# A change to a kernel

A Trainium2 kernel in Tile for eight cores. Each change is traced through the code before it is run; then its result is given, and at the end why.

## The inputs

From the reference program:

~~~python
kernel_name = 'mk_audio_tower_d1_tok_audfeat2048_r4_d5baf7'
~~~

The reference program's inputs, by name, type and shape, before any split over the cores:

~~~text
x: bfloat16 [8, 750, 320]
L0_tok_ln_pre_g: bfloat16 [640]
L0_tok_ln_pre_b: bfloat16 [640]
L0_tok_router_w: bfloat16 [8, 640]
L0_tok_router_b: bfloat16 [8]
L0_tok_shared_w12: bfloat16 [256, 640]
L0_tok_shared_w3: bfloat16 [512, 128]
L0_tok_experts_w12: bfloat16 [8, 256, 640]
L0_tok_experts_w3: bfloat16 [8, 512, 128]
L0_tok_ln_post_g: bfloat16 [512]
L0_tok_ln_post_b: bfloat16 [512]
L0_attn_Wq: bfloat16 [2048, 512]
L0_attn_bq: bfloat16 [2048]
L0_attn_Wk: bfloat16 [512, 512]
L0_attn_bk: bfloat16 [512]
L0_attn_Wv: bfloat16 [512, 512]
L0_attn_bv: bfloat16 [512]
L0_attn_Wo: bfloat16 [512, 2048]
L0_ffn_gate_w: bfloat16 [8, 512]
L0_ffn_w_gate: bfloat16 [8, 512, 352]
L0_ffn_w_up: bfloat16 [8, 512, 352]
L0_ffn_w_down: bfloat16 [8, 352, 512]
L0_ffn_shgate_w: bfloat16 [512]
L0_ffn_shw_gate: bfloat16 [512, 704]
L0_ffn_shw_up: bfloat16 [512, 704]
L0_ffn_shw_down: bfloat16 [704, 512]
~~~

## The kernel

This version passes the check below. Parts that the changes do not touch are left out, as marked.

~~~python
from concourse import libnrt, mybir
import concourse.bass as bass
from concourse.masks import make_identity
BF = mybir.dt.bfloat16
F32 = mybir.dt.float32
F16 = mybir.dt.float16
ACT = mybir.ActivationFunctionType
ALU = mybir.AluOpType
AX = mybir.AxisListType
T = 375
NT = [128, 128, 119]
E = 8
HF = 352
HS = 704
CAP = 128
REG = 384
NS = E * REG
EP = 5
PC = E - EP
ND = EP * REG
def input_shard_spec():
    return {"x": (("core_a", "core_b", "hbm"), None, None)}
def kernel(tc, ins, outs):
# ... lines 24 to 26 left out
    with tc.sbuf_pool(name="w", bufs=1) as wp, tc.sbuf_pool(name="c", bufs=1) as cp, \
            tc.sbuf_pool(name="s", bufs=2) as sp, tc.psum_pool(name="ps", bufs=1) as psp, \
            tc.tile_pool(name="dram", bufs=1, space=bass.MemoryType.DRAM) as dp:
        def bank(tag, bufs, shape, dt):
            t = psp.tile([128, 512 if dt == F32 else 1024], dt, name=tag, tag=tag, bufs=bufs)
            f = 1
            for v in shape[1:]:
                f *= v
            t = t[0:shape[0], 0:f]
            return t.rearrange("p (a b) -> p a b", a=shape[1]) if len(shape) == 3 else t
        def mm(shape, dt=F32):
            return bank("mm", 4, shape, dt)
        def acct(shape, dt=F32):
            return bank("acc", 3, shape, dt)
        def sm(shape, dt=F32):
            return bank("sm", 1, shape, dt)
        aw = tc.alloc_tile_pool(name="aw", bufs=1)
        tp = tc.alloc_tile_pool(name="tok", bufs=1)
        def after(inst, dep):
            tc.add_manual_dep(inst.ins, dep.ins.name, mybir.DependencyInfo(mybir.DependencyClass.Sync, mybir.DependencyReason.DATA),
                              reason="order")
        def order(inst, dep):
            tc.add_manual_dep(inst.ins, dep.ins.name, mybir.DependencyInfo(mybir.DependencyClass.NoSync, mybir.DependencyReason.SCHED_ONLY),
                              reason="order")
        pid = nc.partition_id()
        idb = cp.tile([128, 128], BF, name="idb")
        make_identity(nc, idb[:])
        idh = cp.tile([128, 128], F16, name="idh")
        make_identity(nc, idh[:])
        mhalf = cp.tile([128, 1], F32, name="mhalf")
        nc.vector.memset(mhalf[:], -0.5)
        ones = cp.tile([128, 128], BF, name="ones")
        nc.vector.memset(ones[:], 1.0)
        dum = cp.tile([128, 1], F32, name="dum")
        nc.scalar.activation(out=dum[:], in_=mhalf[:], func=ACT.Silu)
        pwm = bank("sm", 1, [128, 512], F32)
        def warm_up(c, w, dep=None):
            for v in range(c):
                m_ = (nc.tensor.matmul(pwm[:, 0:w * 128], lhsT=ones[:], rhs=ones[:].unsqueeze(1).to_broadcast([128, w, 128]), start=True, stop=True))
                if dep is not None and v == 0:
                    after(m_, dep)
        warm_up(12, 4)
        xt = tp.tile([128, 3, 640], BF, name="xt")
# ... lines 70 to 74 left out
        rows = cp.tile([10, 128], BF, name="rows")
        rowb = cp.tile([16, 128], BF, name="rowb")
        rw = cp.tile([8, 640], BF, name="rw")
        rb_bc = cp.tile([128, 8], BF, name="rb_bc")
        gw = cp.tile([9, 512], BF, name="gw")
        pg = cp.tile([128, 512], BF, name="pg")
        pb = cp.tile([128, 512], BF, name="pb")
        bk = cp.tile([128, 512], BF, name="bk")
        bvb = cp.tile([128, 512], BF, name="bvb")
# ... lines 84 to 86 left out
        w12T = tp.tile([128, 5, 9 * 256], BF, name="w12T")
        w3T = tp.tile([128, 1, 9 * 512], BF, name="w3T")
        wkT = aw.tile([128, 4, 512], BF, name="wkT")
        wvT = aw.tile([128, 4, 512], BF, name="wvT")
        wqT = aw.tile([128, 4, 2048], BF, name="wqT")
        woT = aw.tile([128, 16, 512], BF, name="woT")
        wgf = wp.tile([128, 4 * E * HF + 32], BF, name="wg")
        wuf = wp.tile([128, 4 * E * HF + 32], BF, name="wu")
        nc.vector.memset(wgf[:, 4 * E * HF:], 0.0)
        nc.vector.memset(wuf[:, 4 * E * HF:], 0.0)
        wg = wgf[:, 0:4 * E * HF].rearrange("p (k e h) -> p k e h", k=4, e=E)
        wu = wuf[:, 0:4 * E * HF].rearrange("p (k e h) -> p k e h", k=4, e=E)
        swg = wp.tile([128, 4, 768], BF, name="swg")
        swu = wp.tile([128, 4, 640], BF, name="swu")
        swd = wp.tile([128, 6, 512], BF, name="swd")
        nc.sync.dma_start_transpose(out=w12T[:, :, 2048:2304], in_=ins["L0_tok_shared_w12"][:, :])
        xT = tp.tile([128, 5, 384], BF, name="xT", tag="xa")
# ... lines 104 to 127 left out
        def load_gu(v):
            k = v // 2
            wt, nm = ((wg, "L0_ffn_w_gate"), (wu, "L0_ffn_w_up"))[v % 2]
            return nc.sync.dma_start(out=wt[:, k, :, :], in_=ins[nm][:, k * 128:(k + 1) * 128, :].rearrange("e p h -> p e h"))
        last_stat = [None, None]
        def stats(src_chunks, n, eps, dep=None):
            st = sp.tile([128, len(src_chunks), 6], F32, name="st", bufs=3)
            for c, a in enumerate(src_chunks):
                bs = nc.vector.bn_stats(out=st[:n, c, :], in_=a)
                if dep is not None:
                    after(bs, dep)
            mv = sp.tile([128, 2], F32, name="mv", bufs=3)
            nc.vector.bn_aggr(out=mv[:n, :], in_=st[:n])
            rs = sp.tile([128, 1], F32, name="rs", bufs=3)
            last_stat[0] = nc.vector.tensor_scalar_add(rs[:n], mv[:n, 1:2], eps)
            last_stat[1] = nc.gpsimd.tensor_tensor(out=rs[:n], in0=rs[:n], in1=mhalf[:n], op=ALU.pow)
            return mv, rs
        def normalize(dst, src, mv, rs, n):
            return nc.vector.tensor_scalar(out=dst, in0=src, scalar1=mv[:n, 0:1], scalar2=rs[:n, 0:1],
                                           op0=ALU.subtract, op1=ALU.mult)
        def normalize_act(dst, src, mv, rs, n):
            nm = sp.tile([128, 1], F32, name="nm", bufs=3)
            nc.gpsimd.tensor_scalar(out=nm[:n], in0=mv[:n, 0:1], scalar1=rs[:n, 0:1], scalar2=-1.0, op0=ALU.mult, op1=ALU.mult)
            nc.scalar.activation(out=dst, in_=src, func=ACT.Identity, scale=rs[:n, 0:1], bias=nm[:n, 0:1])
        colv = cp.tile([128, 10], F32, name="colv")
        bq1 = cp.tile([128, 16], F32, name="bq1")
        nbq = cp.tile([128, 16], F32, name="nbq")
        bqc = cp.tile([128, 16], F32, name="bqc")
        rwT = cp.tile([128, 5, 8], BF, name="rwT")
        gwT = cp.tile([128, 4, 9], BF, name="gwT")
        nxT = tp.tile([128, 5, 384], F16, name="nxT")
        n16 = cp.tile([128, 3, 640], F16, name="n16", tag="hn")
        combT = cp.tile([16, 384], F16, name="combT")
        ln = cp.tile([128, 3, 512], F16, name="ln")
        sel = cp.tile([16, 8, 128], BF, name="sel")
        c1 = cp.tile([128, 8], F32, name="c1")
        c0 = cp.tile([128, 8], F32, name="c0")
        prs = cp.tile([128, 4, 32], F32, name="prs")
        mvs, rss = [], []
        def pre_ln(i, dep=None):
            mv, rs = stats([xt[:, i, 0:320], xt[:, i, 320:640]], 128, 1e-6, dep)
            mvs.append(mv)
            rss.append(rs)
            return normalize(n16[:, i, :], xt[:, i, :], mv, rs, 128)
        pre_ln(0)
        norm1 = pre_ln(1)
        tri = cp.tile([128, 128], BF, name="tri")
        nc.gpsimd.affine_select(out=tri[:], in_=ones[:], compare_op=ALU.is_gt, fill=0.0, base=0,
                                pattern=[[1, 128]], channel_multiplier=-1)
        iota8 = cp.tile([128, 8], F32, name="iota8")
        nc.gpsimd.iota(iota8[:], pattern=[[1, 8]], base=0, channel_multiplier=0, allow_small_or_imprecise_dtypes=True)
        xg = dp.tile([NS, 512], F16, name="xg")
        yd = dp.tile([ND, 512], BF, name="yd")
        p = mm([128, 10], BF)
        nc.tensor.transpose(p[:], rows[:], idb[0:10, 0:10])
        nc.scalar.copy(colv[:], p[:])
        p = mm([128, 5, 8], BF)
        for k in range(5):
            nc.tensor.transpose(p[:, k, :], rw[:, k * 128:(k + 1) * 128], idb[0:8, 0:8])
        nc.scalar.copy(rwT[:], p[:])
        rgb = cp.tile([128, 2, 5, 8], F32, name="rgb")
        rg = cp.tile([128, 5, 32], BF, name="rg")
        for v in range(2):
            nc.gpsimd.tensor_tensor(out=rgb[:, v], in0=rwT[:], in1=colv[:, v * 5:v * 5 + 5].unsqueeze(2).to_broadcast([128, 5, 8]), op=ALU.mult)
            nc.gpsimd.tensor_copy(rg[:, :, v * 16:v * 16 + 8], rgb[:, v])
            last_rg = nc.gpsimd.tensor_tensor(out=rg[:, :, v * 16 + 8:v * 16 + 16], in0=rgb[:, v], in1=rg[:, :, v * 16:v * 16 + 8], op=ALU.subtract)
        id2 = cp.tile([16, 8], BF, name="id2")
        after(nc.gpsimd.tensor_tensor(out=id2[:], in0=idb[0:16, 0:8], in1=idb[0:16, 8:16], op=ALU.add), last_rg)
        nc.gpsimd.tensor_copy(sel[:], id2[:].unsqueeze(2).to_broadcast([16, 8, 128]))
        def pre_T(k, i0, i1):
            p = (acct if k < 3 else mm)([128, (i1 - i0) * 128], F16)
            for i in range(i0, i1):
                nc.tensor.transpose(p[:, (i - i0) * 128:(i - i0 + 1) * 128], n16[:, i, k * 128:(k + 1) * 128], idh[:])
            dst = nxT[:, k, i0 * 128:i1 * 128]
            if k % 2 == 1:
                return nc.scalar.activation(out=dst, in_=p[:], func=ACT.Identity, scale=colv[:, k:k + 1], bias=colv[:, 5 + k:6 + k])
            else:
                return nc.vector.tensor_scalar(out=dst, in0=p[:], scalar1=colv[:, k:k + 1], scalar2=colv[:, 5 + k:6 + k],
                                        op0=ALU.mult, op1=ALU.add)
# ... lines 207 to 209 left out
        actT = tp.tile([128, 9, 384], F16, name="actT", tag="xa")
        eorder = [8] + list(range(8))
        gmm = [None]
        def tok_gu(es, t0, w):
# ... lines 214 to 221 left out
            s = sp.tile([128, 512], F32, name="st_", bufs=2)
# ... lines 223 to 242 left out
        lg = cp.tile([128, 3, 8], F32, name="lg")
        mx = cp.tile([128, 3, 8], F32, name="mx")
        ex = cp.tile([128, 3, 8], F32, name="ex")
        mk = cp.tile([128, 3, 8], F32, name="mk")
        z = cp.tile([128, 3], F32, name="z")
        d = cp.tile([128, 3], F32, name="d")
        comb = cp.tile([128, 3, 16], F16, name="comb")
# ... lines 250 to 261 left out
        et = cp.tile([128, 3, 8], F32, name="et")
# ... lines 263 to 283 left out
        tiles = list(range(3))
        lT = cp.tile([128, 4, 384], F16, name="lT")
        sk = cp.tile([128, 3, 512], BF, name="sk")
        va = cp.tile([128, 3, 4, 130], BF, name="va")
        nc.gpsimd.memset(va[:, :, :, 128:130], 1.0)
        h = cp.tile([128, 3, 512], F32, name="h", tag="hn")
# ... lines 290 to 308 left out
        def kv_T(i):
            p = mm([128, 4, 128], F16)
            for k in range(4):
                nc.tensor.transpose(p[:, k, :], ln[:, i, k * 128:(k + 1) * 128], idh[:])
            nc.scalar.copy(lT[:, :, i * 128:(i + 1) * 128], p[:])
        def kv_stage(i):
# ... lines 315 to 322 left out
            ek = sp.tile([128, 512], BF, name="ek")
            kp = pk
            if i == 2:
                kp = sp.tile([128, 512], F32, name="kp")
# ... lines 327 to 342 left out
        after(nc.scalar.activation(out=dum[:], in_=dum[:], func=ACT.Exp), lsilu)
# ... lines 344 to 356 left out
        wdp = tc.alloc_tile_pool(name="wdp", bufs=1)
        tp2 = tc.alloc_tile_pool(name="att", bufs=1)
        wd = wdp.tile([128, E, 3, 512], BF, name="wd")
        attT = tp2.tile([128, 16, 384], F16, name="attT")
        sqT = tp2.tile([128, 8, 384], BF, name="sqT")
        kv = cp.tile([128, 4, 130], BF, name="kv")
        nc.gpsimd.memset(sqT[:, :, T:384], 1.0)
        def kv_group(g):
            pkv = acct([128, 2, 130])
            for v in range(2):
                for i in range(3):
                    n = NT[i]
                    nc.tensor.matmul(pkv[:, v, :], lhsT=sk[:n, i, (g + v) * 128:(g + v + 1) * 128], rhs=va[:n, i, g + v, :], start=i == 0, stop=i == 2)
            if g == 0:
                nc.vector.tensor_copy(kv[:, 0:2, :], pkv[:])
            else:
                nc.scalar.copy(kv[:, 2:4, :], pkv[:])
        def q_mm(pq, hh, t0, t1):
            for k in range(4):
                nc.tensor.matmul(pq[:, t0:t1], lhsT=wqT[:, k, hh * 128:(hh + 1) * 128], rhs=lT[:, k, t0:t1], start=k == 0, stop=k == 3)
        def q_head(hh):
            if hh in early:
                pq = early[hh]
                q_mm(pq, hh, 256, T)
            else:
                pq = mm([128, 384])
                q_mm(pq, hh, 0, T)
            eq = sp.tile([128, 384], BF, name="eq", bufs=3)
            if hh == 1:
                nc.vector.tensor_scalar(out=eq[:, 0:T], in0=pq[:, 0:T], scalar1=bqc[:, hh:hh + 1], scalar2=0.0, op0=ALU.add, op1=ALU.min)
                nc.scalar.activation(out=eq[:, 0:T], in_=eq[:, 0:T], func=ACT.Exp)
            else:
                nc.scalar.activation(out=eq[:, 0:T], in_=pq[:, 0:T], func=ACT.Relu, scale=-1.0, bias=nbq[:, hh:hh + 1])
                nc.scalar.activation(out=eq[:, 0:T], in_=eq[:, 0:T], func=ACT.Exp, scale=-1.0)
            return nc.vector.scalar_tensor_tensor(out=sqT[:, hh % 8, 0:T], in0=pq[:, 0:T], scalar=bq1[:, hh:hh + 1], in1=eq[:, 0:T], op0=ALU.add, op1=ALU.max)
        rns = {}
        def att_group(g, i):
            n = 128
            if i == 0:
                pn = sm([128, 3, 4])
                for ii in range(3):
                    for j in range(4):
                        hh = g * 4 + j
                        nc.tensor.matmul(pn[:, ii, j:j + 1], lhsT=sqT[:, hh % 8, ii * 128:(ii + 1) * 128], rhs=kv[:, g, 128:129], start=True, stop=True)
                rn = sp.tile([128, 3, 4], F32, name="rn", bufs=2)
                nc.vector.tensor_scalar_add(rn[:], pn[:], 1e-6)
                nc.vector.reciprocal(rn[:], rn[:])
                rns[g] = rn
            rn = rns[g][:, i, :]
            po = acct([128, 4, 128])
            for j in range(4):
                hh = g * 4 + j
                nc.tensor.matmul(po[:n, j, :], lhsT=sqT[:, hh % 8, i * 128:i * 128 + n], rhs=kv[:, g, 0:128], start=True, stop=True)
            at = tp2.tile([128, 512], F16, name="at", bufs=5)
            nc.vector.tensor_mul(at[:n, :].rearrange("p (j e) -> p j e", j=4), po[:n],
                                 rn.unsqueeze(2).to_broadcast([n, 4, 128]))
            if g < 3:
                nc.sync.dma_start_transpose(out=attT[:, g * 4:(g + 1) * 4, i * 128:(i + 1) * 128], in_=at[:])
            return at
        def att_T(i, at):
            p = mm([128, 4, 128], F16)
            for j in range(4):
                nc.tensor.transpose(p[:, j, :], at[:, j * 128:(j + 1) * 128], idh[:])
            nc.scalar.copy(attT[:, 12:16, i * 128:(i + 1) * 128], p[:])
# ... lines 421 to 425 left out
        for hh in range(3):
            early[hh] = acct([128, 384])
            q_mm(early[hh], hh, 0, 256)
        kv_T(2)
        kv_stage(2)
        for g in range(4):
            lq = q_head(g * 4)
            if g < 2:
                after(load_gu(g + 2), lq)
            if g == 1:
                zt = sp.tile([128, 512], F16, name="zt", tag="l2lo", bufs=3)
                nc.gpsimd.memset(zt[:], 0.0)
                after(nc.sync.dma_start(out=xg[:].rearrange("(s p) d -> p s d", p=REG)[0:128], in_=zt[:].unsqueeze(1).to_broadcast([128, 8, 512])), lq)
            q_head(g * 4 + 1)
            if g == 0:
                kv_group(0)
                kv_group(2)
            else:
                att_group(g - 1, 0)
            q_head(g * 4 + 2)
# ... lines 446 to 450 left out
        dum2 = cp.tile([128, 1], F32, name="dum2")
        after(nc.scalar.activation(out=dum2[:], in_=mhalf[:], func=ACT.Silu), last_q)
        for v in (4, 5, 6, 7):
            after(load_gu(v), last_q)
        for j in range(2):
            after(nc.sync.dma_start(out=wd[:, :, j, :], in_=ins["L0_ffn_w_down"][:, j * 128:(j + 1) * 128, :].rearrange("e p h -> p e h")), last_q)
        after(nc.sync.dma_start(out=wd[0:96, :, 2, :], in_=ins["L0_ffn_w_down"][:, 256:352, :].rearrange("e p h -> p e h")), last_q)
        h2 = h
        l2 = ln
        l2T = lT
        hm = cp.tile([128, 3, 8], F32, name="hm")
        scat = []
        base8 = cp.tile([1, 8], BF, name="base8")
        nc.gpsimd.tensor_scalar_mul(base8[:], iota8[0:1, :], float(REG))
        ok2 = cp.tile([128, 3, 2], F32, name="ok2")
        wk = cp.tile([128, 3, 2], F32, name="wk")
        slotg = cp.tile([128, 3, 2], mybir.dt.uint32, name="slotg")
        hi8 = cp.tile([128, 3, 8], mybir.dt.uint32, name="hi8")
        oh = cp.tile([128, 3, 2, 8], F32, name="oh")
        msk = cp.tile([128, 3, 8], BF, name="msk")
        th = cp.tile([128, 3], F32, name="th")
        tw = cp.tile([128, 3, 2], F32, name="tw")
        wts = cp.tile([128, 3, 3], F32, name="wts")
        op = cp.tile([128, 3, 2, 8], F32, name="op")
        ef = cp.tile([128, 3, 2], F32, name="ef")
        pos = cp.tile([128, 3, 2], F32, name="pos")
        slc = cp.tile([128, 3, 2], F32, name="slc")
        sl2 = cp.tile([128, 3, 2], F32, name="sl2")
        slot = cp.tile([128, 3, 2], mybir.dt.uint32, name="slot")
        def wo_part(pw, i, h0, h1):
            n = 128
            for hh in range(h0, h1):
                nc.tensor.matmul(pw[:n], lhsT=attT[:, hh, i * 128:i * 128 + n], rhs=woT[:, hh, :], start=hh == 0, stop=hh == 15)
        def wo_post(pw, i):
            n = 128
            nc.vector.tensor_add(h2[:n, i, :], pw[:n], h[:n, i, :])
            mv, rs = stats([h2[:n, i, :]], n, 1e-5)
            normalize(l2[:n, i, :], h2[:n, i, :], mv, rs, n)
            l2n = sp.tile([128, 512], F32, name="kp")
            normalize_act(l2n[:n, :], h2[:n, i, :], mv, rs, n)
            l2lo = sp.tile([128, 512], F16, name="l2lo", tag="l2lo", bufs=3)
            (nc.vector if i == 2 else nc.gpsimd).tensor_sub(l2lo[:n, :], l2n[:n, :], l2[:n, i, :])
            return l2lo
        def l2_stage(i, l2lo):
# ... lines 495 to 502 left out
            loT = sp.tile([128, 4, 128], F16, name="loT", bufs=2)
# ... lines 504 to 520 left out
            nc.vector.tensor_tensor(out=op[:, i], in0=oh[:, i], in1=pp[:].unsqueeze(1).to_broadcast([128, 2, 8]), op=ALU.mult)
            with nc.allow_low_precision(reason="one small integer and zeros"):
                ls = nc.vector.tensor_reduce(out=slot[:, i, :], in_=op[:, i], axis=AX.X, op=ALU.add)
            for k in range(2):
                scat.append(nc.gpsimd.indirect_dma_start(
                    out=xg[:], out_offset=bass.IndirectOffsetOnAxis(ap=slot[:n, i, k:k + 1], axis=0),
                    in_=l2[:n, i, :], in_offset=None, bounds_check=NS - 1, oob_is_err=False))
            return ls
        def weights(ls):
            order(nc.vector.tensor_sub(th[:], hm[:, :, 0], hm[:, :, 1]), ls)
            nc.scalar.activation(out=tw[:, :, 0], in_=th[:], func=ACT.Tanh, scale=0.5)
            order(nc.gpsimd.tensor_copy(sl2[:], slot[:]), scat[5])
            nc.gpsimd.tensor_scalar(out=wts[:, :, 0], in0=tw[:, :, 0], scalar1=0.5, scalar2=0.5, op0=ALU.mult, op1=ALU.add)
            nc.gpsimd.tensor_scalar(out=wts[:, :, 1], in0=tw[:, :, 0], scalar1=-0.5, scalar2=0.5, op0=ALU.mult, op1=ALU.add)
            order(nc.gpsimd.tensor_scalar(out=wts[:, :, 2], in0=tw[:, :, 1], scalar1=0.5, scalar2=0.5, op0=ALU.mult, op1=ALU.add), scat[5])
            nc.gpsimd.tensor_scalar(out=slc[:], in0=sl2[:], scalar1=float(-ND), scalar2=None, op0=ALU.add)
            order(nc.gpsimd.tensor_copy(ef[:], hi8[:, :, 0:2]), scat[5])
            nc.gpsimd.tensor_scalar(out=pos[:], in0=ef[:], scalar1=float(-REG), scalar2=None, op0=ALU.mult)
            nc.gpsimd.tensor_add(pos[:], pos[:], sl2[:])
            nc.gpsimd.tensor_scalar(out=ok2[:], in0=pos[:], scalar1=float(CAP), scalar2=None, op0=ALU.is_lt)
            nc.gpsimd.tensor_scalar(out=ef[:], in0=ef[:], scalar1=float(EP), scalar2=None, op0=ALU.is_lt)
            nc.gpsimd.tensor_mul(ok2[:], ok2[:], ef[:])
            nc.gpsimd.tensor_mul(wk[:], wts[:, :, 0:2], ok2[:])
            nc.gpsimd.tensor_mul(ef[:], sl2[:], ok2[:])
            nc.gpsimd.tensor_copy(slotg[:], ef[:])
        def combine_matrix(i):
            sc = f2.tile([128, PC * 128], F16, name="sc", bufs=3)
            s2 = f2.tile([128, PC * 128], F16, name="sc2", bufs=1)
            for k, t in enumerate((sc, s2)):
                order(nc.vector.tensor_scalar(out=t[:], in0=iota2[:], scalar1=slc[:, i, k:k + 1], scalar2=wts[:, i, k:k + 1],
                                              op0=ALU.is_equal, op1=ALU.mult), last_sh)
            nc.vector.tensor_add(sc[:], sc[:], s2[:])
            return sc
        pw = [mm([128, 512]) for i in range(3)]
        wo_part(pw[0], 0, 0, 8)
        ats = [att_group(3, i) for i in range(3)]
# ... lines 557 to 567 left out
        wo_part(pw[2], 2, 12, 16)
        with tc.high_priority():
            lo2 = wo_post(pw[2], 2)
        tp2.release()
        f2 = tc.alloc_tile_pool(name="ffn", bufs=1)
        shT = f2.tile([128, 3072], BF, name="shT", tag="shy")[:, 0:2304].rearrange("p (j t) -> p j t", j=6)
        xgT = f2.tile([128, 4, E * CAP], F16, name="xgT")
        def shared_gu(j, t0, t1):
            w = t1 - t0
            bk_ = acct if t0 == 0 and j % 2 == 1 else mm
            g = bk_([128, w])
            for k in range(4):
                nc.tensor.matmul(g[:], lhsT=swg[:, k, j * 128:(j + 1) * 128], rhs=l2T[:, k, t0:t1], start=k == 0, stop=k == 3)
            s = sp.tile([128, 384], BF, name="s", bufs=3)
            if j == 5:
                nc.scalar.activation(out=s[64:128, 0:w], in_=g[0:64], func=ACT.Silu)
                return nc.vector.tensor_mul(shT[64:128, j, t0:t1], s[64:128, 0:w], g[64:128])
            u = bk_([128, w])
            for k in range(4):
                nc.tensor.matmul(u[:], lhsT=swu[:, k, j * 128:(j + 1) * 128], rhs=l2T[:, k, t0:t1], start=k == 0, stop=k == 3)
            nc.scalar.activation(out=s[:, 0:w], in_=g[:], func=ACT.Silu)
            return nc.vector.tensor_mul(shT[:, j, t0:t1], s[:, 0:w], u[:])
# ... lines 590 to 594 left out
        for j in range(6):
            if j == 1:
                with tc.high_priority():
                    ls = l2_stage(2, lo2)
                weights(ls)
            shared_gu(j, 128, 256)
        for j in range(6):
            last_sh = shared_gu(j, 256, T)
        pt = sm([128, 8])
        for j in range(3):
            nc.tensor.matmul(pt[:], lhsT=ones[:NT[j], :], rhs=msk[:NT[j], j, :], start=j == 0, stop=j == 2)
        cnt = cp.tile([128, 1], F32, name="cnt")
        cnti = cp.tile([128, 1], mybir.dt.int32, name="cnti")
        nc.vector.tensor_reduce(out=cnt[:], in_=pt[:], axis=AX.X, op=ALU.max)
        nc.vector.tensor_copy(cnti[:], cnt[:])
        def shared_down(i, j0, j1, acc=None):
            if acc is None:
                acc = acct([128, 512])
            for j in range(j0, j1):
                q = 64 if j == 5 else 0
                nc.tensor.matmul(acc[:], lhsT=shT[q:, j, i * 128:(i + 1) * 128], rhs=swd[q:, j, :], start=j == 0, stop=j == 5)
            if j1 == 6:
                nc.vector.scalar_tensor_tensor(out=h2[:, i, :], in0=acc[:], scalar=wts[:, i, 2:3], in1=h2[:, i, :], op0=ALU.mult, op1=ALU.add)
            return acc
        for a_ in range(6):
            for b_ in range(a_):
                tc.declare_no_dep(scat[a_].ins, scat[b_].ins, reason="every token has a slot of its own")
        for e in range(E):
            ld = nc.sync.dma_start_transpose(out=xgT[:, :, e * CAP:(e + 1) * CAP], in_=xg[e * REG:e * REG + CAP, :])
            for a_ in range(6):
                tc.add_manual_dep(ld.ins, scat[a_].ins.name, mybir.DependencyInfo(mybir.DependencyClass.Sync, mybir.DependencyReason.DATA), reason="gathered rows")
        for i in range(3):
            shared_down(i, 0, 6)
        def expert_gu(e):
            g = mm([128, 384])
            u = mm([128, 384])
            for (dst, wf) in ((g, wgf), (u, wuf)):
                for j in range(3):
                    for k in range(4):
                        c = (k * E + e) * HF + j * 128
                        nc.tensor.matmul(dst[:, j * 128:(j + 1) * 128], lhsT=wf[:, c:c + 128], rhs=xgT[:, k, e * CAP:(e + 1) * CAP],
                                         start=k == 0, stop=k == 3)
            s = sp.tile([128, 384], BF, name="s", bufs=3)
            nc.scalar.activation(out=s[:], in_=g[:], func=ACT.Silu)
            a = sp.tile([128, 384], BF, name="a", bufs=3)
            nc.vector.tensor_mul(a[:], s[:], u[:])
            return a
        def expert_down(e, a):
            y = acct([128, 512]) if e < EP else mm([128, 512])
            for j in range(3):
                m = min(128, HF - j * 128)
                nc.tensor.matmul(y[:], lhsT=a[:m, j * 128:(j + 1) * 128], rhs=wd[:m, e, j, :], start=j == 0, stop=j == 2)
            ys = sp.tile([128, 512], BF, name="ys", bufs=3)
            if e % 2 == 0 or e == E - 1:
                nc.scalar.copy(ys[:], y[:])
            else:
                nc.vector.tensor_copy(ys[:], y[:])
            if e < EP:
                nc.sync.dma_start(out=yd[e * REG:e * REG + CAP, :], in_=ys[:])
            return ys
        iota2 = f2.tile([128, PC * 128], F16, name="iota2")
        nc.gpsimd.iota(iota2[:].rearrange("p (v c) -> p v c", v=PC), pattern=[[REG, PC], [1, 128]], base=0, channel_multiplier=0, allow_small_or_imprecise_dtypes=True)
        cT = f2.tile([128, PC, 384], F16, name="cT")
        yg = f2.tile([128, 3072], BF, name="yg", tag="shy").rearrange("p (j d) -> p j d", j=6)
        def gather_rows():
            for i in range(3):
                n = NT[i]
                for k in range(2):
                    nc.gpsimd.indirect_dma_start(
                        out=yg[:n, i * 2 + k, :], out_offset=None, in_=yd[:],
                        in_offset=bass.IndirectOffsetOnAxis(ap=slotg[:n, i, k:k + 1], axis=0), bounds_check=ND - 1, oob_is_err=False)
        def add_rows(i):
            n = NT[i]
            for k in range(2):
                a_ = nc.vector.scalar_tensor_tensor(out=h2[:n, i, :], in0=yg[:n, i * 2 + k, :], scalar=wk[:n, i, k:k + 1], in1=h2[:n, i, :],
                                                    op0=ALU.mult, op1=ALU.add)
                if i > 0 and k == 0:
                    after(a_, done[i - 1])
        prev = None
        yss = {}
        for e in range(E):
            a = expert_gu(e)
            if prev is not None:
                yss[e - 1] = expert_down(e - 1, prev)
                if e == EP:
                    gather_rows()
            prev = a
            if e == 2:
                scs = [combine_matrix(i) for i in range(3)]
            if e == 4:
                for v in range(PC):
                    p = mm([128, 384], F16)
                    for i in range(3):
                        nc.tensor.transpose(p[:, i * 128:(i + 1) * 128], scs[i][:, v * 128:(v + 1) * 128], idh[:])
                    nc.vector.tensor_copy(cT[:, v, :], p[:])
        acc = [acct([128, 512]) for i in range(3)]
        for v in range(PC - 1):
            for i in range(3):
                nc.tensor.matmul(acc[i][:], lhsT=cT[:, v, i * 128:(i + 1) * 128], rhs=yss[EP + v][:], start=v == 0, stop=False)
        yss[E - 1] = expert_down(E - 1, prev)
        mine = sk
        done = []
        for i in range(3):
            last_c = nc.tensor.matmul(acc[i][:], lhsT=cT[:, PC - 1, i * 128:(i + 1) * 128], rhs=yss[E - 1][:], start=False, stop=True)
        over = nc.values_load(cnti[0:1, 0:1], min_val=0, max_val=T)
        with tc.If(over > CAP):
            fc = sp.tile([128, 3, 8], F16, name="fc", bufs=1)
            fw = sp.tile([128, 2], F32, name="fw")
            fo = sp.tile([128, 2, 8], F32, name="fo")
            nc.vector.memset(fc[96:128, 2, :], 0.0)
            for i in range(3):
                n = NT[i]
                nc.vector.tensor_scalar(out=fw[:n], in0=pos[:n, i, :], scalar1=float(CAP), scalar2=None, op0=ALU.is_ge)
                nc.vector.tensor_mul(fw[:n], fw[:n], wts[:n, i, 0:2])
                nc.vector.tensor_tensor(out=fo[:n], in0=oh[:n, i], in1=fw[:n].unsqueeze(2).to_broadcast([n, 2, 8]), op=ALU.mult)
                nc.vector.tensor_add(fc[:n, i, :], fo[:n, 0, :], fo[:n, 1, :])
            pc = sm([8, 384], F16)
            for i in range(3):
                order(nc.tensor.transpose(pc[:, i * 128:(i + 1) * 128], fc[:, i, :], idh[:]), last_c)
            nc.vector.tensor_copy(combT[0:8, :], pc[:])
            for e in range(E):
                fa = []
                for j in range(3):
# ... lines 718 to 725 left out
                    if j == 0:
                        cb = sm([128, T])
                        nc.tensor.matmul(cb[:], lhsT=sel[0:8, e, :], rhs=combT[0:8, 0:T], start=True, stop=True)
                        cbs = sp.tile([128, 384], BF, name="cbs", tag="eq", bufs=3)[:, 0:T]
                        nc.scalar.copy(cbs[:], cb[:])
                    s = sp.tile([128, 384], BF, name="s", bufs=3)
                    nc.scalar.activation(out=s[:m, 0:T], in_=g[:m], func=ACT.Silu)
                    a = sp.tile([128, 384], BF, name="a", bufs=3)
                    nc.vector.tensor_mul(a[:m, 0:T], s[:m, 0:T], u[:m])
                    nc.vector.tensor_mul(a[:m, 0:T], a[:m, 0:T], cbs[:m])
                    fa.append(a)
                for i in range(3):
                    n = NT[i]
                    y = mm([128, 512])
                    for j in range(3):
                        m = min(128, HF - j * 128)
                        nc.tensor.matmul(y[:n, :], lhsT=fa[j][:m, i * 128:i * 128 + n], rhs=wd[:m, e, j, :], start=j == 0, stop=j == 2)
                    nc.vector.tensor_add(h2[:n, i, :], y[:n, :], h2[:n, i, :])
        for i in range(3):
            add_rows(i)
            done.append(nc.vector.tensor_add(mine[:, i, :], acc[i][:], h2[:, i, :]))
        f2.release()
        wdp.release()
        aw.release()
        f3 = tc.alloc_tile_pool(name="fin", bufs=1)
        every = [f3.tile([128, 8, 512], BF, name=f"every{i}") for i in range(3)]
        inv = {libnrt.physical_to_logical_core_id(p, 0): p for p in range(128)}
        every_aps = [t[:] for t in every]
        for i in range(3):
            n = NT[i]
            nc.scalar.dma_start(out=out[0, i * 128:i * 128 + n, :], in_=mine[:n, i, :])
        with tc.collective(replica_groups=[list(range(8))], shared_outs=every_aps, sems=3) as cc:
            for arm in tc.SwitchCoreId([mybir.EngineType.Pool], n=128):
                r = arm.logical % 8
                root = inv[arm.logical - r]
                to = libnrt.PhysicalAddress.from_phys(root)
                for i in range(3):
                    if r > 0:
                        cc.remote_dma(every[i][:, r, :], mine[:, i, :], remote_sem=cc.sems[i], pid=to.pnc, routing_id=to.rid,
                                      dma_engine_mask=libnrt.get_dma_mask_from_physical(arm.pa.phys, root))
                if r == 0:
                    cc.wait_entry_barrier(synchronizes=every_aps)
                    for i in range(3):
                        inc = sum(bin(libnrt.get_dma_mask_from_physical(inv[arm.logical + v], root)).count("1") for v in range(1, 8))
                        cc.wait_inc(cc.sems[i], inc, acquire=[every[i][:]])
        with tc.If(pid == 0):
            for i in range(3):
                n = NT[i]
                nc.sync.dma_start(out=out[1:8, i * 128:i * 128 + n, :].rearrange("b t d -> t b d"), in_=every[i][:n, 1:8, :])
        f3.release()
~~~

## The check

Each version is built for the chip and then run in the instruction-level simulator with its race detector on. The run must end, and the outputs must be finite and agree with the reference within bounds. A version can fail by a data race, a semaphore race, a deadlock, NaN or inf, wrong values, a read of memory that it has not written, or a refusal by the build. The simulator fills memory that was never written with NaN and refuses most reads of bytes that still belong to an earlier tile. Tile gives a tile its slot at its first write; tiles of one tag take their slots in the order in which the code first writes them, while other ready work may be reordered; a deadlock over slots is found when the kernel is built.

## Change 1, to the kernel above

~~~diff
--- before.py
+++ after.py
@@ -15,7 +15,7 @@
 CAP = 128
 REG = 384
 NS = E * REG
-EP = 5
+EP = 3
 PC = E - EP
 ND = EP * REG
 def input_shard_spec():
@@ -86,10 +86,10 @@
         nc.scalar.dma_start(out=rw[:], in_=ins["L0_tok_router_w"][:, :])
         w12T = tp.tile([128, 5, 9 * 256], BF, name="w12T")
         w3T = tp.tile([128, 1, 9 * 512], BF, name="w3T")
-        wkT = aw.tile([128, 4, 512], BF, name="wkT")
-        wvT = aw.tile([128, 4, 512], BF, name="wvT")
-        wqT = aw.tile([128, 4, 2048], BF, name="wqT")
-        woT = aw.tile([128, 16, 512], BF, name="woT")
+        wkT = aw.tile([128, 4, 512], BF, name="wkT", tag="wkT")
+        wvT = aw.tile([128, 4, 512], BF, name="wvT", tag="wvT")
+        wqT = aw.tile([128, 4, 2048], BF, name="wqT", tag="wqT")
+        woT = aw.tile([128, 16, 512], BF, name="woT", tag="woT")
         wgf = wp.tile([128, 4 * E * HF + 32], BF, name="wg")
         wuf = wp.tile([128, 4 * E * HF + 32], BF, name="wu")
         nc.vector.memset(wgf[:, 4 * E * HF:], 0.0)
@@ -178,6 +178,7 @@
         nc.gpsimd.iota(iota8[:], pattern=[[1, 8]], base=0, channel_multiplier=0, allow_small_or_imprecise_dtypes=True)
         xg = dp.tile([NS, 512], F16, name="xg")
         yd = dp.tile([ND, 512], BF, name="yd")
+        wt = dp.tile([NS, 2], F32, name="wt")
         p = mm([128, 10], BF)
         nc.tensor.transpose(p[:], rows[:], idb[0:10, 0:10])
         nc.scalar.copy(colv[:], p[:])
@@ -436,6 +437,7 @@
                 zt = sp.tile([128, 512], F16, name="zt", tag="l2lo", bufs=3)
                 nc.gpsimd.memset(zt[:], 0.0)
                 after(nc.sync.dma_start(out=xg[:].rearrange("(s p) d -> p s d", p=REG)[0:128], in_=zt[:].unsqueeze(1).to_broadcast([128, 8, 512])), lq)
+                after(nc.sync.dma_start(out=wt[:].flatten().rearrange("(p f) -> p f", p=128), in_=zt[:, 0:NS * 4 // 128].bitcast(F32)), lq)
             q_head(g * 4 + 1)
             if g == 0:
                 kv_group(0)
@@ -460,6 +462,7 @@
         l2T = lT
         hm = cp.tile([128, 3, 8], F32, name="hm")
         scat = []
+        wsc = []
         base8 = cp.tile([1, 8], BF, name="base8")
         nc.gpsimd.tensor_scalar_mul(base8[:], iota8[0:1, :], float(REG))
         ok2 = cp.tile([128, 3, 2], F32, name="ok2")
@@ -474,7 +477,8 @@
         op = cp.tile([128, 3, 2, 8], F32, name="op")
         ef = cp.tile([128, 3, 2], F32, name="ef")
         pos = cp.tile([128, 3, 2], F32, name="pos")
-        slc = cp.tile([128, 3, 2], F32, name="slc")
+        wtk = cp.tile([128, 3, 2, 2], F32, name="wtk")
+        nc.gpsimd.iota(wtk[:, :, :, 1], pattern=[[128, 3], [0, 2]], base=0, channel_multiplier=1, allow_small_or_imprecise_dtypes=True)
         sl2 = cp.tile([128, 3, 2], F32, name="sl2")
         slot = cp.tile([128, 3, 2], mybir.dt.uint32, name="slot")
         def wo_part(pw, i, h0, h1):
@@ -533,7 +537,7 @@
             nc.gpsimd.tensor_scalar(out=wts[:, :, 0], in0=tw[:, :, 0], scalar1=0.5, scalar2=0.5, op0=ALU.mult, op1=ALU.add)
             nc.gpsimd.tensor_scalar(out=wts[:, :, 1], in0=tw[:, :, 0], scalar1=-0.5, scalar2=0.5, op0=ALU.mult, op1=ALU.add)
             order(nc.gpsimd.tensor_scalar(out=wts[:, :, 2], in0=tw[:, :, 1], scalar1=0.5, scalar2=0.5, op0=ALU.mult, op1=ALU.add), scat[5])
-            nc.gpsimd.tensor_scalar(out=slc[:], in0=sl2[:], scalar1=float(-ND), scalar2=None, op0=ALU.add)
+            nc.gpsimd.tensor_copy(wtk[:, :, :, 0], wts[:, :, 0:2])
             order(nc.gpsimd.tensor_copy(ef[:], hi8[:, :, 0:2]), scat[5])
             nc.gpsimd.tensor_scalar(out=pos[:], in0=ef[:], scalar1=float(-REG), scalar2=None, op0=ALU.mult)
             nc.gpsimd.tensor_add(pos[:], pos[:], sl2[:])
@@ -543,14 +547,11 @@
             nc.gpsimd.tensor_mul(wk[:], wts[:, :, 0:2], ok2[:])
             nc.gpsimd.tensor_mul(ef[:], sl2[:], ok2[:])
             nc.gpsimd.tensor_copy(slotg[:], ef[:])
-        def combine_matrix(i):
-            sc = f2.tile([128, PC * 128], F16, name="sc", bufs=3)
-            s2 = f2.tile([128, PC * 128], F16, name="sc2", bufs=1)
-            for k, t in enumerate((sc, s2)):
-                order(nc.vector.tensor_scalar(out=t[:], in0=iota2[:], scalar1=slc[:, i, k:k + 1], scalar2=wts[:, i, k:k + 1],
-                                              op0=ALU.is_equal, op1=ALU.mult), last_sh)
-            nc.vector.tensor_add(sc[:], sc[:], s2[:])
-            return sc
+            for i in range(3):
+                for k in range(2):
+                    wsc.append(nc.gpsimd.indirect_dma_start(
+                        out=wt[:], out_offset=bass.IndirectOffsetOnAxis(ap=slot[:NT[i], i, k:k + 1], axis=0),
+                        in_=wtk[:NT[i], i, k, :], in_offset=None, bounds_check=NS - 1, oob_is_err=False))
         pw = [mm([128, 512]) for i in range(3)]
         wo_part(pw[0], 0, 0, 8)
         ats = [att_group(3, i) for i in range(3)]
@@ -570,7 +571,7 @@
             lo2 = wo_post(pw[2], 2)
         tp2.release()
         f2 = tc.alloc_tile_pool(name="ffn", bufs=1)
-        shT = f2.tile([128, 3072], BF, name="shT", tag="shy")[:, 0:2304].rearrange("p (j t) -> p j t", j=6)
+        shT = f2.tile([128, 6, 384], BF, name="shT")
         xgT = f2.tile([128, 4, E * CAP], F16, name="xgT")
         def shared_gu(j, t0, t1):
             w = t1 - t0
@@ -607,95 +608,24 @@
         cnti = cp.tile([128, 1], mybir.dt.int32, name="cnti")
         nc.vector.tensor_reduce(out=cnt[:], in_=pt[:], axis=AX.X, op=ALU.max)
         nc.vector.tensor_copy(cnti[:], cnt[:])
-        def shared_down(i, j0, j1, acc=None):
-            if acc is None:
-                acc = acct([128, 512])
-            for j in range(j0, j1):
+        HV = (slice(0, 256), slice(256, 512))
+        def shared_down(i, v):
+            acc = (acct if v == 0 else mm)([128, 256])
+            for j in range(6):
                 q = 64 if j == 5 else 0
-                nc.tensor.matmul(acc[:], lhsT=shT[q:, j, i * 128:(i + 1) * 128], rhs=swd[q:, j, :], start=j == 0, stop=j == 5)
-            if j1 == 6:
-                nc.vector.scalar_tensor_tensor(out=h2[:, i, :], in0=acc[:], scalar=wts[:, i, 2:3], in1=h2[:, i, :], op0=ALU.mult, op1=ALU.add)
-            return acc
+                lm = nc.tensor.matmul(acc[:], lhsT=shT[q:, j, i * 128:(i + 1) * 128], rhs=swd[q:, j, HV[v]], start=j == 0, stop=j == 5)
+            nc.vector.scalar_tensor_tensor(out=h2[:, i, HV[v]], in0=acc[:], scalar=wts[:, i, 2:3], in1=h2[:, i, HV[v]], op0=ALU.mult, op1=ALU.add)
+            return lm
         for a_ in range(6):
             for b_ in range(a_):
                 tc.declare_no_dep(scat[a_].ins, scat[b_].ins, reason="every token has a slot of its own")
+                tc.declare_no_dep(wsc[a_].ins, wsc[b_].ins, reason="every token has a slot of its own")
         for e in range(E):
             ld = nc.sync.dma_start_transpose(out=xgT[:, :, e * CAP:(e + 1) * CAP], in_=xg[e * REG:e * REG + CAP, :])
             for a_ in range(6):
                 tc.add_manual_dep(ld.ins, scat[a_].ins.name, mybir.DependencyInfo(mybir.DependencyClass.Sync, mybir.DependencyReason.DATA), reason="gathered rows")
         for i in range(3):
-            shared_down(i, 0, 6)
-        def expert_gu(e):
-            g = mm([128, 384])
-            u = mm([128, 384])
-            for (dst, wf) in ((g, wgf), (u, wuf)):
-                for j in range(3):
-                    for k in range(4):
-                        c = (k * E + e) * HF + j * 128
-                        nc.tensor.matmul(dst[:, j * 128:(j + 1) * 128], lhsT=wf[:, c:c + 128], rhs=xgT[:, k, e * CAP:(e + 1) * CAP],
-                                         start=k == 0, stop=k == 3)
-            s = sp.tile([128, 384], BF, name="s", bufs=3)
-            nc.scalar.activation(out=s[:], in_=g[:], func=ACT.Silu)
-            a = sp.tile([128, 384], BF, name="a", bufs=3)
-            nc.vector.tensor_mul(a[:], s[:], u[:])
-            return a
-        def expert_down(e, a):
-            y = acct([128, 512]) if e < EP else mm([128, 512])
-            for j in range(3):
-                m = min(128, HF - j * 128)
-                nc.tensor.matmul(y[:], lhsT=a[:m, j * 128:(j + 1) * 128], rhs=wd[:m, e, j, :], start=j == 0, stop=j == 2)
-            ys = sp.tile([128, 512], BF, name="ys", bufs=3)
-            if e % 2 == 0 or e == E - 1:
-                nc.scalar.copy(ys[:], y[:])
-            else:
-                nc.vector.tensor_copy(ys[:], y[:])
-            if e < EP:
-                nc.sync.dma_start(out=yd[e * REG:e * REG + CAP, :], in_=ys[:])
-            return ys
-        iota2 = f2.tile([128, PC * 128], F16, name="iota2")
-        nc.gpsimd.iota(iota2[:].rearrange("p (v c) -> p v c", v=PC), pattern=[[REG, PC], [1, 128]], base=0, channel_multiplier=0, allow_small_or_imprecise_dtypes=True)
-        cT = f2.tile([128, PC, 384], F16, name="cT")
-        yg = f2.tile([128, 3072], BF, name="yg", tag="shy").rearrange("p (j d) -> p j d", j=6)
-        def gather_rows():
-            for i in range(3):
-                n = NT[i]
-                for k in range(2):
-                    nc.gpsimd.indirect_dma_start(
-                        out=yg[:n, i * 2 + k, :], out_offset=None, in_=yd[:],
-                        in_offset=bass.IndirectOffsetOnAxis(ap=slotg[:n, i, k:k + 1], axis=0), bounds_check=ND - 1, oob_is_err=False)
-        def add_rows(i):
-            n = NT[i]
-            for k in range(2):
-                a_ = nc.vector.scalar_tensor_tensor(out=h2[:n, i, :], in0=yg[:n, i * 2 + k, :], scalar=wk[:n, i, k:k + 1], in1=h2[:n, i, :],
-                                                    op0=ALU.mult, op1=ALU.add)
-                if i > 0 and k == 0:
-                    after(a_, done[i - 1])
-        prev = None
-        yss = {}
-        for e in range(E):
-            a = expert_gu(e)
-            if prev is not None:
-                yss[e - 1] = expert_down(e - 1, prev)
-                if e == EP:
-                    gather_rows()
-            prev = a
-            if e == 2:
-                scs = [combine_matrix(i) for i in range(3)]
-            if e == 4:
-                for v in range(PC):
-                    p = mm([128, 384], F16)
-                    for i in range(3):
-                        nc.tensor.transpose(p[:, i * 128:(i + 1) * 128], scs[i][:, v * 128:(v + 1) * 128], idh[:])
-                    nc.vector.tensor_copy(cT[:, v, :], p[:])
-        acc = [acct([128, 512]) for i in range(3)]
-        for v in range(PC - 1):
-            for i in range(3):
-                nc.tensor.matmul(acc[i][:], lhsT=cT[:, v, i * 128:(i + 1) * 128], rhs=yss[EP + v][:], start=v == 0, stop=False)
-        yss[E - 1] = expert_down(E - 1, prev)
-        mine = sk
-        done = []
-        for i in range(3):
-            last_c = nc.tensor.matmul(acc[i][:], lhsT=cT[:, PC - 1, i * 128:(i + 1) * 128], rhs=yss[E - 1][:], start=False, stop=True)
+            last_c = shared_down(i, 0)
         over = nc.values_load(cnti[0:1, 0:1], min_val=0, max_val=T)
         with tc.If(over > CAP):
             fc = sp.tile([128, 3, 8], F16, name="fc", bufs=1)
@@ -741,35 +671,118 @@
                         m = min(128, HF - j * 128)
                         nc.tensor.matmul(y[:n, :], lhsT=fa[j][:m, i * 128:i * 128 + n], rhs=wd[:m, e, j, :], start=j == 0, stop=j == 2)
                     nc.vector.tensor_add(h2[:n, i, :], y[:n, :], h2[:n, i, :])
+        ax = aw.tile([128, 4, 512], BF, name="ax", tag="wvT").rearrange("p a b -> p (a b)")[:, 0:PC * 384].rearrange("p (a b) -> p a b", a=PC)
+        ev = [aw.tile([128, 4, 8, 256], BF, name=f"every{v}", tag=t) for v, t in enumerate(("wqT", "woT"))]
+        def expert_gu(e):
+            g = mm([128, 384])
+            u = mm([128, 384])
+            for (dst, wf) in ((g, wgf), (u, wuf)):
+                for j in range(3):
+                    for k in range(4):
+                        c = (k * E + e) * HF + j * 128
+                        nc.tensor.matmul(dst[:, j * 128:(j + 1) * 128], lhsT=wf[:, c:c + 128], rhs=xgT[:, k, e * CAP:(e + 1) * CAP],
+                                         start=k == 0, stop=k == 3)
+            s = sp.tile([128, 384], BF, name="s", bufs=3)
+            nc.scalar.activation(out=s[:], in_=g[:], func=ACT.Silu)
+            a = sp.tile([128, 384], BF, name="a", bufs=3) if e < EP else ax[:, e - EP, :]
+            nc.vector.tensor_mul(a[:], s[:], u[:])
+            return a
+        def expert_down(e, a, v=None):
+            w = 512 if v is None else 256
+            y = (mm if v == 1 or e == E - 1 else acct)([128, w])
+            for j in range(3):
+                m = min(128, HF - j * 128)
+                nc.tensor.matmul(y[:], lhsT=a[:m, j * 128:(j + 1) * 128], rhs=wd[:m, e, j, :] if v is None else wd[:m, e, j, HV[v]], start=j == 0, stop=j == 2)
+            ys = f2.tile([128, 512], BF, name="ys", bufs=2) if v is None else f2.tile([128, 256], BF, name="yh", bufs=2 * PC)
+            if e % 2 == 0 or e == E - 1:
+                nc.scalar.copy(ys[:], y[:])
+            else:
+                nc.vector.tensor_copy(ys[:], y[:])
+            if v is None:
+                nc.sync.dma_start(out=yd[e * REG:e * REG + CAP, :], in_=ys[:])
+            else:
+                yss[e, v] = ys
+        iotat = f2.tile([128, 384], F16, name="iotat")
+        nc.gpsimd.iota(iotat[:], pattern=[[1, 384]], base=0, channel_multiplier=0, allow_small_or_imprecise_dtypes=True)
+        cT = aw.tile([128, 4, 512], F16, name="cT", tag="wkT").rearrange("p a b -> p (a b)")[:, 0:PC * 384].rearrange("p (a b) -> p a b", a=PC)
+        wsl = f2.tile([128, PC, 2], F32, name="wsl")
+        nc.sync.dma_start(out=wsl[:], in_=wt[:].rearrange("(e s) c -> s e c", s=REG)[0:CAP, EP:E, :])
+        yg = [ev[c // 4][:, 3].rearrange("p (a b) d -> p a (b d)", b=2)[:, c % 4] for c in (0, 1, 2, 4, 5, 6)]
+        def gather_rows():
+            for i in range(3):
+                n = NT[i]
+                for k in range(2):
+                    nc.gpsimd.indirect_dma_start(
+                        out=yg[i * 2 + k][:n], out_offset=None, in_=yd[:],
+                        in_offset=bass.IndirectOffsetOnAxis(ap=slotg[:n, i, k:k + 1], axis=0), bounds_check=ND - 1, oob_is_err=False)
+        def add_rows(i):
+            n = NT[i]
+            for k in range(2):
+                nc.vector.scalar_tensor_tensor(out=h2[:n, i, :], in0=yg[i * 2 + k][:n], scalar=wk[:n, i, k:k + 1], in1=h2[:n, i, :],
+                                               op0=ALU.mult, op1=ALU.add)
+        def comb(acc, i, e, v):
+            nc.tensor.matmul(acc[:], lhsT=cT[:, e - EP, i * 128:(i + 1) * 128], rhs=yss[e, v][:], start=e == EP, stop=e == E - 1)
+        mine = sk
+        def finish(acc, i, v):
+            nc.vector.tensor_add(mine[:, i, HV[v]], acc[:], h2[:, i, HV[v]])
+        yss = {}
+        am = {}
+        for e in range(E):
+            am[e] = expert_gu(e)
+            if e > 0:
+                expert_down(e - 1, am[e - 1], 0 if e > EP else None)
+                if e == EP:
+                    gather_rows()
+            if e == EP:
+                for v in range(PC):
+                    nc.vector.tensor_scalar(out=cT[:, v, :], in0=iotat[:], scalar1=wsl[:, v, 1:2], scalar2=wsl[:, v, 0:1],
+                                            op0=ALU.is_equal, op1=ALU.mult)
+        acc = [acct([128, 256]) for i in range(3)]
         for i in range(3):
             add_rows(i)
-            done.append(nc.vector.tensor_add(mine[:, i, :], acc[i][:], h2[:, i, :]))
-        f2.release()
-        wdp.release()
-        aw.release()
-        f3 = tc.alloc_tile_pool(name="fin", bufs=1)
-        every = [f3.tile([128, 8, 512], BF, name=f"every{i}") for i in range(3)]
+        for e in range(EP, E - 2):
+            for i in range(3):
+                comb(acc[i], i, e, 0)
+        expert_down(E - 1, am[E - 1], 0)
+        for i in range(3):
+            comb(acc[i], i, E - 2, 0)
+        for i in range(3):
+            comb(acc[i], i, E - 1, 0)
+            finish(acc[i], i, 0)
+        for i in range(2):
+            shared_down(i, 1)
+        for e in range(EP, E):
+            expert_down(e, am[e], 1)
+        shared_down(2, 1)
+        for i in range(3):
+            acc[i] = acct([128, 256])
+            for e in range(EP, E):
+                comb(acc[i], i, e, 1)
+            finish(acc[i], i, 1)
+        pieces = [(i, v) for v in range(2) for i in range(3)]
+        every = [ev[v][:, i] for i, v in pieces]
         inv = {libnrt.physical_to_logical_core_id(p, 0): p for p in range(128)}
-        every_aps = [t[:] for t in every]
-        for i in range(3):
+        for i, v in pieces:
             n = NT[i]
-            nc.scalar.dma_start(out=out[0, i * 128:i * 128 + n, :], in_=mine[:n, i, :])
-        with tc.collective(replica_groups=[list(range(8))], shared_outs=every_aps, sems=3) as cc:
+            nc.scalar.dma_start(out=out[0, i * 128:i * 128 + n, HV[v]], in_=mine[:n, i, HV[v]])
+        with tc.collective(replica_groups=[list(range(8))], shared_outs=every, sems=6) as cc:
             for arm in tc.SwitchCoreId([mybir.EngineType.Pool], n=128):
                 r = arm.logical % 8
                 root = inv[arm.logical - r]
                 to = libnrt.PhysicalAddress.from_phys(root)
-                for i in range(3):
+                for c, (i, v) in enumerate(pieces):
                     if r > 0:
-                        cc.remote_dma(every[i][:, r, :], mine[:, i, :], remote_sem=cc.sems[i], pid=to.pnc, routing_id=to.rid,
+                        cc.remote_dma(every[c][:, r, :], mine[:, i, HV[v]], remote_sem=cc.sems[c], pid=to.pnc, routing_id=to.rid,
                                       dma_engine_mask=libnrt.get_dma_mask_from_physical(arm.pa.phys, root))
                 if r == 0:
-                    cc.wait_entry_barrier(synchronizes=every_aps)
-                    for i in range(3):
+                    cc.wait_entry_barrier(synchronizes=every)
+                    for c in range(6):
                         inc = sum(bin(libnrt.get_dma_mask_from_physical(inv[arm.logical + v], root)).count("1") for v in range(1, 8))
-                        cc.wait_inc(cc.sems[i], inc, acquire=[every[i][:]])
+                        cc.wait_inc(cc.sems[c], inc, acquire=[every[c]])
         with tc.If(pid == 0):
-            for i in range(3):
+            for c, (i, v) in enumerate(pieces):
                 n = NT[i]
-                nc.sync.dma_start(out=out[1:8, i * 128:i * 128 + n, :].rearrange("b t d -> t b d"), in_=every[i][:n, 1:8, :])
-        f3.release()
+                nc.sync.dma_start(out=out[1:8, i * 128:i * 128 + n, HV[v]].rearrange("b t d -> t b d"), in_=every[c][:n, 1:8, :])
+        f2.release()
+        wdp.release()
+        aw.release()
~~~

### Trace

1. Hunks in the diff's order.
 - `EP = 3`: PC becomes 5 and ND becomes 1152.
 - Tags `wkT`, `wvT`, `wqT`, `woT` are added in pool `aw`.
 - DRAM tile `wt` is [3072, 2] F32. It is zeroed from `zt` on the sync queue.
 - List `wsc` is added, and `wtk` [128,3,2,2] replaces `slc`. Six indirect scatters on gpsimd write `wt`.
 - `combine_matrix` is removed. `shT` loses its tag `shy`.
 - `shared_down` works in halves of 256 columns. `declare_no_dep` is added among the `wsc`.
 - The overflow `If` moves ahead of the experts.
 - `ax`, `ev`, `cT` reuse slots of `aw`; `iotat`, `wsl`, `ys`, `yh` live in `f2`; `yg` lies inside `ev`.
 - The collective sends six pieces on six semaphores. The pool `fin` is gone.

2. Sizes of the reused slots. `ax` needs 5*384 = 1920 of 2048 elements, and `cT` the same in 2-byte F16. `ev[v]` is 4*8*256 = 8192 elements, equal to `wqT` (4*2048) and `woT` (16*512). `yg` takes `ev[c // 4][:, 3]`, 8*256 = 4 rows of 512, at c%4 = 0, 1, 2 in each. The received pieces are at `[:, 0]` to `[:, 2]`, so the two uses are disjoint.

3. Space. Old `f2`: 6144 + 8192 + 3*768 + 768 + 768 + 2304 = 20480 bytes. New: 4608 + 8192 + 2*1024 + 10*512 + 768 + 40 = 20776 before padding. The `ys` of `sp` gives back 3072, and 24576 of `fin` vanish. The sum closes.

4. Does the zero fill cover `wt`? `zt[:, 0:NS * 4 // 128]` is 96 F16 columns, 48 F32 after the bitcast; 128*48 = 6144 = 3072*2. Every byte is written, so unused slots read weight 0 and index 0.

5. Is the new combine matrix right? `pattern=[[128, 3], [0, 2]]` with `channel_multiplier=1` writes 128*i + p, the token number, and `wtk[:, :, :, 0]` its weight. Slot e*384 + pos receives the pair. `wsl` reads slots 0 to 127 for experts 3 to 7, shape [128,5,2]. `cT[:, v, :]` is the weight where `iotat` equals the token, else 0. `lhsT=cT[:, e - EP, i * 128:...]` contracts slots into tokens. Numbers up to 383 are exact in F16. An overflowing token sits at pos >= 128 and is not read here. The arithmetic holds.

6. Experts 0 to 2. `expert_down(2, am[2], None)` runs at e = 3, then `gather_rows()`. `slotg` is zero where `ok2` is zero, and row 0 of `yd` is written by expert 0. Valid indices end at 2*384+127 = 895, below 1152. No unwritten row is read.

7. Can PSUM slots lock up? `expert_gu` takes two of four `mm` banks, freed by the Silu and the multiply. `expert_down` e = 0 to 6 uses `acct`; e = 7 uses `mm`. The three `acc` tiles are first written by `comb(acc[i], i, 3, 0)`, after `expert_down(6, ..., 0)`. They hold all three `acct` banks until `finish`; in between only `expert_down(7, ..., 0)` allocates, from `mm`. The second half uses `mm`, then takes `acct` again after `finish`. `yh` has ten buffers for ten allocations, so no slot is reused. Each accumulator has its own bank, so interleaved `start` flags do not clear one another's bits.

8. Values of `h2`. First halves of the shared result come before the `If`, gathered rows in `add_rows`, second halves in `shared_down(i, 1)`. Each column half meets every addend before its `finish`. `comb` is rebound as a function only after the tile's printed users. l2_stage and the fallback's gate lines are partly left out.

9. Neighbours on gpsimd. The six scatters follow the copy into `wtk` and read `slot`, which the vector engine has written; Tile tracks both reads. Pool issues them in order after the zero fill's wait, which one wait at `wsc[0]` gives to all six.

10. Who orders the read of `wt`? It is `nc.sync.dma_start(out=wsl[:], in_=wt[:]....)`, on another queue. Every scatter names `out=wt[:]`, the whole tensor, so each later scatter covers the earlier one as writer. The new line `tc.declare_no_dep(wsc[a_].ins, wsc[b_].ins, ...)` removes the order among all 15 pairs. A wait on `wsc[5]` alone then carries no wait on `wsc[0]` to `wsc[4]`.

11. Does queue order help? The Trainium skill's page "DMA: Bandwidth & Descriptors" states that two DMAs on one engine or queue are not ordered in completion, and that a dependent DMA needs the first one's completion semaphore. So, by that page, Pool's issue order alone cannot stand for it.

12. Does another line close it? For the same situation on `xg`, each transposing load receives six explicit edges: `for a_ in range(6): tc.add_manual_dep(ld.ins, scat[a_].ins.name, ...Sync...)`. Those name `scat`, not `wsc`; the `wsc` are issued after all six `scat`. No printed line adds an edge from the `wsl` load to any `wsc`. What remains is whether Tile's access history keeps all six overlapping writers for the reader. The explicit loop beside `xg` suggests it keeps only the last; the printed lines do not settle it.

13. Is there a wait by accident? Sync's earlier instructions wait on `scat`, not `wsc`. The gather on Pool comes later and concerns `yd`. `wsc[0]` may thus be writing 8-byte rows while `wsl` reads slots 0 to 127 of experts 3 to 7.

14. The collective. Senders write `ev` slices on the root only behind the entry barrier over `every`, and each of the six pieces has its own semaphore and `wait_inc`. `mine` is written by `finish` on all 128 partitions for both halves. This closes.

15. Weighing. Shapes, space, PSUM slots and values hold. The access in doubt is the `wsl` load against `wsc[0]` to `wsc[4]`, if only the last writer is tracked. The forecast is a data race on `wt`, with doubt left for a tracker that retains every writer.

Verdict before the run: it fails with a data race (chance of passing: 40 in 100).

### Result

The version passed the check.

## Why change 1 passed

A near version deadlocked:

~~~text
concourse.bass_interp.DeadlockException: Deadlock detected!
Tile acc_2592 (needed by I-2593, InstMatmult from kernel.py::695) is waiting for a slot of tag 'acc' (without tag= or offset=, a tile's tag is its name) of pool 'ps' (bufs=3); all of that tag's slots are held by acc_2574, acc_2575, acc_2576.
Tile mm_2647 (needed by I-2648, InstMatmult from kernel.py::695) is waiting for a slot of tag 'mm' (without tag= or offset=, a tile's tag is its name) of pool 'ps' (bufs=4); all of that tag's slots are held by mm_2623, mm_2629, mm_2635, mm_2641.
If the tiles on a line above must be live at the same time, raise bufs= for their tag or give some of them another tag.
[cut]
~~~

From that version to this one:

~~~diff
--- before.py
+++ after.py
@@ -690,5 +690,5 @@
         def expert_down(e, a, v=None):
             w = 512 if v is None else 256
-            y = (mm if v == 1 else acct)([128, w])
+            y = (mm if v == 1 or e == E - 1 else acct)([128, w])
             for j in range(3):
                 m = min(128, HF - j * 128)
~~~

The tightest place is the three banks of tag `acc`. `comb(acc[i], i, e, 0)` first writes the three accumulators for experts 3 to 5, so they hold every bank until `finish`. `finish` needs expert 7's term, which needs `expert_down(E - 1, am[E - 1], 0)`. That call needs a bank of its own, and `(mm if v == 1 or e == E - 1 else acct)` takes it from `mm`, which has four.

The near version lacked `or e == E - 1`. Its message shows one side of the cycle: `acc_2592` waits for tag `acc`, held by `acc_2574`, `acc_2575` and `acc_2576`, which fit the three accumulators. The second line is likely a consequence. The held `mm` tiles stand 6 ids apart, which fits `expert_down(e, am[e], 1)` for experts 3 to 6. Their copies into `yh` would queue behind expert 7's first `yh`, because tiles of one tag are first written in code order.

The deciding rule, stated by the message, is that a tile waits while all slots of its tag are held. The build stopped there, so nothing reached a chip. The passing version on a chip is not run.

The trace in hindsight. Step 7 closed the place that broke in the near version. Steps 10, 12, 13 and 15 led to a forecast that the run refuted: a race between the `wsl` load, `in_=wt[:]....`, and `wsc[0]` to `wsc[4]`. Step 12 rested on "The explicit loop beside `xg` suggests it keeps only the last"; an explicit edge in the code is no evidence of what the tracker drops.

The printed line `tc.declare_no_dep(wsc[a_].ins, wsc[b_].ins, ...)` names only pairs of scatters. It does not name the load, a separate reader that overlaps all six writers; whether the load keeps an edge to each of them the printed lines do not settle. `gather_rows` likewise reads `yd` after several writers with no manual edge, though those write disjoint rows. The passing version showed no race in the detector, which fits a load that waits for all six scatters; on a chip it is not run. Step 11 quotes its page rightly, and the rule asks only for a completion wait; the clean run does not show for which of the scatters the load has one. The sums of steps 3, 4 and 6 recount correctly.

To carry over. When accumulators take every bank of a PSUM tag, check that each producer that runs after that and whose result they need before release allocates from another tag. When `declare_no_dep` is added between writers, check which pairs it names and which writers the reader still has an edge to before concluding that a reader lost or kept its edges.
